# A change to a kernel

A Trainium2 kernel in raw Bass. Each change is traced through the code before it is run; then its result is given, and at the end why.

## The inputs

From the reference program:

~~~python
kernel_name = 'mk_gnn_preln_d4_gnn_r32_c6fd5d'
~~~

The reference program's inputs, by name, type and shape:

~~~text
x: float32 [3125, 64]
src: int32 [103125]
dst: int32 [103125]
edge_attr_64: float32 [103125, 64]
edge_attr_64_n2: float32 [103125, 64]
edge_type_8: int32 [103125]
edge_weight: float32 [103125]
L0_gnn_W_self: float32 [2, 64, 64]
L0_gnn_W_neigh: float32 [2, 64, 64]
L0_gnn_b_neigh: float32 [2, 64]
L1_gnn_a_mu0: float32 [64]
L1_gnn_a_ls0: float32 [64]
L1_gnn_a_mu1: float32 [64]
L1_gnn_a_ls1: float32 [64]
L1_gnn_W0: float32 [64, 64]
L1_gnn_b0: float32 [64]
L1_gnn_W1: float32 [64, 64]
L1_gnn_b1: float32 [64]
L2_gnn_W1l: float32 [64, 320]
L2_gnn_b1l: float32 [320]
L2_gnn_W1r: float32 [64, 320]
L2_gnn_b1r: float32 [320]
L2_gnn_att1: float32 [5, 64]
L2_gnn_bias1: float32 [64]
L2_gnn_W2l: float32 [64, 320]
L2_gnn_b2l: float32 [320]
L2_gnn_W2r: float32 [64, 320]
L2_gnn_b2r: float32 [320]
L2_gnn_att2: float32 [5, 64]
L2_gnn_bias2: float32 [64]
L2_gnn_Wfc: float32 [64, 64]
L2_gnn_bfc: float32 [64]
L3_gnn_W1: float32 [8, 64, 64]
L3_gnn_Q1: float32 [8, 64, 4]
L3_gnn_K1: float32 [8, 64, 4]
L3_gnn_b1: float32 [64]
L3_gnn_W2: float32 [8, 64, 64]
L3_gnn_Q2: float32 [8, 64, 4]
L3_gnn_K2: float32 [8, 64, 4]
L3_gnn_b2: float32 [64]
~~~

## The kernel

This version passes the check below. Parts that the changes do not touch are left out, as marked.

~~~python
import concourse.bass as bass
from concourse import mybir
from concourse.alu_op_type import AluOpType as ALU
from contextlib import ExitStack
F32 = mybir.dt.float32
BF16 = mybir.dt.bfloat16
I32 = mybir.dt.int32
ACT = mybir.ActivationFunctionType
AX = mybir.AxisListType.X
P = 128
N = 3125
E = 103125
D = 64
# ... lines 14 to 20 left out
HALF = 8
U = 2 * HALF
TURNS = NCH // U
# ... lines 24 to 36 left out
def build(nc, io, out):
    ctx = ExitStack()
    with ctx:
# ... lines 40 to 53 left out
        stash_a = nc.dram_tensor("stash_a", [NG, P, HALF * (HA * D + HA)], F32, kind="Internal").ap()
# ... lines 55 to 103 left out
        with st:
# ... lines 105 to 146 left out
            with nc.Block() as block:
# ... lines 148 to 195 left out
                def _(pool):
# ... lines 197 to 207 left out
                    for t in range(NT):
                        for h in range(2):
                            pool.indirect_dma_start(
                                got[:, t, h, :, :].rearrange("p a k -> p (a k)"), None,
                                meta.rearrange("r a k -> r (a k)"),
                                bass.IndirectOffsetOnAxis(ridx[:, h, t:t + 1], 0)).then_inc(s_got, 16)
# ... lines 214 to 230 left out
                def _(act):
                    act.wait_ge(s_rowsT, 1)
                    nc.scalar.activation(rows7[:, :, :], ps_row[0:NT, 0:2 * P].rearrange("t (k c) -> t k c", k=2),
                                         ACT.Copy).then_inc(s_rowsC, 1)
                    for a in range(NREC):
                        act.wait_ge(s_slotT, a + 1)
                        dest = rec[:, :, a, :] if a in (SRC, SRC_TYPE, BLOCK) else rec[:, :, a, :].bitcast(F32)
                        nc.scalar.activation(dest, ps_turn[:, a % 2, 0:NS].rearrange("p (g e) -> p g e", e=HALF), ACT.Copy).then_inc(s_slotC, 1)
                    act.wait_ge(s_x, 16 * 39)
                    for k in (1, 3):
                        last = nc.scalar.activation(e_ls[:, k, :], e_ls[:, k, :], ACT.Exp)
                    last.then_inc(s_slotC, 1)
# ... lines 243 to 352 left out
                    def _(act):
                        norm(act, None, "scalar", tiles)
                    @block.vector
                    def _(dve):
                        norm(None, dve, "vector", tiles)
            n_norm[0] += 1
        class Counted:
            def __init__(self, name, credit=0):
                self.sem, self.base, self.credit = sem(name), 0, credit
            def at(self, n):
                return self.base + self.credit + n
            def over(self, n):
                self.base += self.credit + n
        staged = [Counted(f"staged_{h}") for h in range(2)]
        gathered = [Counted(f"gathered_{j}") for j in range(U)]
        stashed = [Counted(f"stashed_{h}", 16) for h in range(2)]
        loaded = [Counted(f"loaded_{h}") for h in range(2)]
        attr_loaded = [Counted(f"attr_loaded_{j}") for j in range(U)]
        msg_made = Counted("messages_made")
# ... lines 372 to 380 left out
        sp_seen = sem("sp_saw_stash")
# ... lines 382 to 386 left out
        def stage_half(sp, stage, i, h, others=()):
            sp.wait_ge(chunk_done.sem, chunk_done.at((i - 1) * U + HALF * (h + 1)))
            for c in others:
                sp.sem_inc(sp_seen, 1)
                sp.wait_ge(c.sem, c.at(16 * i))
                sp.sem_inc(sp_seen, 1)
            sp.dma_start(stage[:, h, :, :].rearrange("p a e -> p (a e)"),
                         slots[bass.ds(2 * i + h, 1), :, :].rearrange("o p r -> (o p) r")).then_inc(staged[h].sem, 16)
        def gather_loop(pool, stage, G, width, table, field):
            with pool.Fori(0, TURNS) as i:
                for h in range(2):
                    pool.wait_ge(staged[h].sem, staged[h].at(16 * i + 16))
                    pool.sem_inc(pool_seen, 1)
                    for j in range(HALF * h, HALF * (h + 1)):
                        pool.indirect_dma_start(G[:, j, 0:width], None, table,
                                                bass.IndirectOffsetOnAxis(stage[:, h, field, j % HALF:j % HALF + 1], 0)
# ... lines 403 to 410 left out
        def sum_chunk(ps_sum, S, j, M, width, block):
            return nc.tensor.matmul(ps_sum[0:BN, bass.ds(block * P, width)], S[:, j, :], M,
# ... lines 413 to 422 left out
        def dense(cat, k, pieces, take, before=None, after=None, sp_program=None, between=None, pool_program=None):
            phase[0] += 1
            es = ExitStack()
            with es:
# ... lines 427 to 429 left out
                with nc.Block() as block:
                    @block.vector
                    def _(dve):
                        if before is not None:
                            before(dve)
                        dve.sem_inc(dense_ready.sem, 1)
                        for b in range(NB):
                            dve.wait_ge(multiplied_b.sem, multiplied_b.at(b + 1))
                            take(dve, b, ps_o[0:BN, b % 2, :, :]).then_inc(taken_b.sem, 1)
                            if between is not None:
                                between(dve, b)
                        if after is not None:
                            dve.wait_ge(taken_b.sem, taken_b.at(NB))
                            after(dve)
                    @block.tensor
                    def _(pe):
                        pe.wait_ge(dense_ready.sem, dense_ready.at(1))
                        def turn(b):
                            if b >= 2:
                                pe.wait_ge(copied_b.sem, copied_b.at(b - 1))
                            nc.tensor.transpose(ps_t[0:k, b % 2, 0:BN], cat[:, b, :], ident[0:BN, 0:BN]).then_inc(turned_b.sem, 1)
                        turn(0)
                        for b in range(NB):
                            if b + 1 < NB:
                                turn(b + 1)
# ... lines 455 to 462 left out
                    def _(act):
                        for b in range(NB):
                            act.wait_ge(turned_b.sem, turned_b.at(b + 1))
                            if b >= 2:
                                act.wait_ge(multiplied_b.sem, multiplied_b.at(b - 1))
                            nc.scalar.activation(catT[0:k, b % 2, 0:BN], ps_t[0:k, b % 2, 0:BN], ACT.Copy).then_inc(copied_b.sem, 1)
                    if sp_program is not None:
                        @block.sync
                        def _(sp):
                            sp_program(sp)
                    if pool_program is not None:
                        @block.gpsimd
                        def _(pool):
                            pool_program(pool)
                dense_ready.over(1)
                for c in (turned_b, copied_b, multiplied_b, taken_b):
                    c.over(NB)
# ... lines 480 to 488 left out
                def _(sp):
                    sp.dma_start(node_table.rearrange("(b p) f -> p b f", p=BN), tile).then_inc(written, 16)
                    sp.wait_ge(written, 16)
        def weighted_sums(SUM, hist):
            phase[0] += 1
            es = ExitStack()
            with es:
                stage = sb("stage", [P, 2, R, HALF], I32, es)
                stage_f = stage[:, :, :, :].bitcast(F32)
                G = sb("gathered_rows", [P, U, D], F32, es)
                M = sb("messages", [P, U, D + 1], F32, es)
# ... lines 500 to 508 left out
                with nc.Block() as block:
                    @block.sync
                    def _(sp):
                        with sp.Fori(0, TURNS) as i:
                            for h in range(2):
                                stage_half(sp, stage, i, h)
                        if hist:
                            sp.wait_ge(hist_made, 1)
                            sp.dma_start(hist_dram.rearrange("(h l) -> l h", l=P), HIST[:, :],
                                         allow_slow_non_contiguous=True).then_inc(hist_stored, 16)
                            sp.wait_ge(hist_stored, 16)
                            sp.dma_start(deg_out[:, :], hist_dram[0:N].rearrange("(b p) -> p b", p=BN),
                                         allow_slow_non_contiguous=True).then_inc(hist_loaded, 16)
                            sp.wait_ge(hist_loaded, 16)
                    @block.gpsimd
                    def _(pool):
                        gather_loop(pool, stage, G, D, node_table, SRC)
                    @block.scalar
                    def _(act):
                        with act.Fori(0, TURNS) as i:
                            for h in range(2):
                                act.wait_ge(staged[h].sem, staged[h].at(16 * i + 16))
                                for j in range(HALF * h, HALF * (h + 1)):
                                    act.wait_ge(gathered[j].sem, gathered[j].at(16 * i + 16))
                                    nc.scalar.activation(M[:, j, 0:D], G[:, j, :], ACT.Copy,
                                                         scale=stage_f[:, h, WEIGHT, j % HALF:j % HALF + 1]).then_inc(msg_made.sem, 1)
                    @block.vector
                    def _(dve):
                        v = nc.vector
                        v.memset(zero[:, :], 0.0)
                        v.memset(M[:, :, D:D + 1], 1.0).then_inc(ready, 1)
                        with dve.Fori(0, TURNS) as i:
                            for h in range(2):
                                dve.wait_ge(staged[h].sem, staged[h].at(16 * i + 16))
# ... lines 543 to 555 left out
                    def _(pe):
# ... lines 557 to 560 left out
                        with pe.Fori(0, TURNS) as i:
                            for j in range(U):
                                h = j // HALF
                                if j % HALF == 0:
                                    pe.wait_ge(staged[h].sem, staged[h].at(16 * i + 16))
                                    pe.sem_inc(pe_seen, 1)
# ... lines 567 to 573 left out
                                pe.wait_ge(msg_made.sem, msg_made.at(i * U + j + 1))
                                sum_chunk(ps_sum, S, j, M[:, j, :], D + 1, at[j % 4]).then_inc(chunk_done.sem, 1)
                        nc.tensor.matmul(ps_hist[:, 0:1], zero[:, 0:P], zero[:, 0:1], start=False, stop=True,
                                         skip_group_check=True).then_inc(finished, 1)
                for c in (*staged, *gathered):
                    c.over(16 * TURNS)
                msg_made.over(NCH)
                onehot_made.over(2 * TURNS)
                chunk_done.over(NCH)
        def attribute_sums(SUM, attr):
            phase[0] += 1
            es = ExitStack()
            with es:
                stage = sb("stage", [P, 2, R, HALF], I32, es)
                stage_f = stage[:, :, :, :].bitcast(F32)
                G = sb("gathered_rows", [P, U, 2 * D], F32, es)
# ... lines 590 to 594 left out
                with nc.Block() as block:
                    @block.sync
                    def _(sp):
                        with sp.Fori(0, TURNS) as i:
                            for h in range(2):
                                stage_half(sp, stage, i, h)
                                for q in range(0, HALF, 4):
                                    first = nc.values_load_multi_w_load_instructions(
                                        rows[0:1, 1, bass.ds(i * U + HALF * h + q, 4)], engines=[mybir.EngineType.SP],
                                        min_val=0, max_val=E - 1, skip_runtime_bounds_check_because="clipped to E - 1")[1]
                                    for k in range(4):
                                        j = HALF * h + q + k
                                        sp.dma_start(A[:, j, :], attr[bass.ds(first[k], C), :]).then_inc(attr_loaded[j].sem, 16)
                    @block.gpsimd
                    def _(pool):
                        gather_loop(pool, stage, G, D, node_table, SRC)
                    @block.vector
                    def _(dve):
                        v = nc.vector
                        v.memset(zero[:, :], 0.0).then_inc(ready, 1)
                        with dve.Fori(0, TURNS) as i:
                            for h in range(2):
                                dve.wait_ge(staged[h].sem, staged[h].at(16 * i + 16))
                                make_onehots(nc.vector, stage_f, S, h).then_inc(onehot_made.sem, 1)
                                for j in range(HALF * h, HALF * (h + 1)):
                                    dve.wait_ge(gathered[j].sem, gathered[j].at(16 * i + 16))
                                    dve.wait_ge(attr_loaded[j].sem, attr_loaded[j].at(16 * i + 16))
                                    v.tensor_tensor(G[:, j, D:2 * D], G[:, j, 0:D], A[:, j, :], ALU.mult).then_inc(msg_made.sem, 1)
# ... lines 623 to 625 left out
                    def _(pe):
# ... lines 627 to 629 left out
                        with pe.Fori(0, TURNS) as i:
                            for j in range(U):
                                h = j // HALF
                                if j % HALF == 0:
                                    pe.wait_ge(staged[h].sem, staged[h].at(16 * i + 16))
                                    pe.sem_inc(pe_seen, 1)
# ... lines 636 to 639 left out
                                pe.wait_ge(msg_made.sem, msg_made.at(i * U + j + 1))
                                sum_chunk(ps_sum, S, j, G[:, j, :], 2 * D, at[j % 4]).then_inc(chunk_done.sem, 1)
                        nc.tensor.matmul(ps_sum[:, 6 * BANK + 3 * P:7 * BANK], zero[:, 0:P], zero[:, 0:P], start=False, stop=True,
                                         skip_group_check=True).then_inc(finished, 1)
                for c in (*staged, *gathered, *attr_loaded):
                    c.over(16 * TURNS)
                msg_made.over(NCH)
                onehot_made.over(2 * TURNS)
                chunk_done.over(NCH)
# ... lines 649 to 655 left out
            has = sb("has", [BN, NB], F32, ls)
# ... lines 657 to 685 left out
            has = sb("has", [BN, NB], F32, ls)
# ... lines 687 to 690 left out
                def _(dve):
                    v = nc.vector
                    link(v.tensor_scalar(norm_of[:, 0, :], deg_out[:, :], 1.0, None, ALU.max))
                    v.tensor_scalar(norm_of[:, 1, :], deg_in[:, :], 1.0, None, ALU.max).then_inc(roots, 1)
                    dve.wait_ge(roots, 2)
                    link(v.reciprocal(norm_of[:, :, :], norm_of[:, :, :]))
                    for k, deg in enumerate((deg_out, deg_in)):
                        link(v.tensor_scalar(has[:, :], deg[:, :], 0.0, None, ALU.is_gt))
                        link(v.tensor_tensor(norm_of[:, k, :], norm_of[:, k, :], has[:, :], ALU.mult))
                    link(v.tensor_tensor(H[:, :, :], H[:, :, :], bcd(norm_of[:, 0, :]), ALU.mult))
                @block.scalar
                def _(act):
                    act.wait_ge(roots, 1)
                    nc.scalar.activation(norm_of[:, :, :], norm_of[:, :, :], ACT.Sqrt).then_inc(roots, 1)
# ... lines 705 to 728 left out
                def _(act):
                    nc.scalar.activation(H[:, :, :], H[:, :, :], ACT.Exp).then_inc(exps, 1)
                @block.vector
                def _(dve):
                    v = nc.vector
                    dve.wait_ge(exps, 1)
                    link(v.tensor_reduce(red[:, :], H[:, :, :], AX, ALU.add))
                    link(v.reciprocal(red[:, :], red[:, :]))
                    link(v.tensor_tensor(H[:, :, :], H[:, :, :], bcd(red[:, :]), ALU.mult))
                    link(v.tensor_tensor(X[:, :, :], X[:, :, :], H[:, :, :], ALU.add))
# ... lines 739 to 742 left out
        def segments_phase():
            phase[0] += 1
            es = ExitStack()
            with es:
# ... lines 747 to 757 left out
                with nc.Block() as block:
                    @block.vector
                    def _(dve):
# ... lines 761 to 782 left out
                        dve.sem_inc(links_made, 1)
# ... lines 784 to 786 left out
                        dve.sem_inc(masks_made, 1)
# ... lines 788 to 807 left out
                    def _(sp):
                        sp.wait_ge(masks_made, 1)
                        sp.dma_start(masks_dram, masks[:, :, :, :].rearrange("p m t c -> p (m t c)")).then_inc(masks_stored, 16)
                        sp.dma_start(row_masks_dram, row_m[:, :, :].rearrange("p m c -> p (m c)")).then_inc(masks_stored, 16)
                        sp.wait_ge(masks_stored, 32)
# ... lines 813 to 824 left out
        def softmax_phase(SCORE, heads, leaky, with_self):
            phase[0] += 1
            es = ExitStack()
            with es:
                masks = sb("masks", [P, 4, NS], F32, es)
                row_m = sb("row_masks", [HA, 6, NS], F32, es)
                A = sb("scores", [P, heads, NS], F32, es)
                AS = sb("self_scores", [P, heads, NS], F32, es) if with_self else None
                W = sb("running", [P, heads, NS], F32, es)
                B = sb("running_back", [P, heads, NS], F32, es)
                row = sb("row", [heads, NS], F32, es)
                carry = sb("carry", [heads, NS], F32, es)
# ... lines 837 to 839 left out
                fields = [(A, h) for h in range(heads)] + [(AS, h) for h in range(heads) if with_self]
# ... lines 841 to 843 left out
                with nc.Block() as block:
                    @block.sync
                    def _(sp):
                        sp.dma_start(masks[:, :, :].rearrange("p m c -> p (m c)"), masks_dram).then_inc(sm_masks_in.sem, 16)
                        sp.dma_start(row_m[:, :, :].rearrange("p m c -> p (m c)"), row_masks_dram).then_inc(sm_masks_in.sem, 16)
                        sp.wait_ge(sm_masks_in.sem, sm_masks_in.at(32))
                    @block.tensor
                    def _(pe):
# ... lines 852 to 857 left out
                        for n, (tile, at) in enumerate(rounds):
                            pe.wait_ge(sm_ends_made.sem, sm_ends_made.at(n + 1))
                            for t in range(NT):
                                last = nc.tensor.transpose(ps_r[0:heads, t * P:(t + 1) * P], by_chunk(tile)[:, :, t, at], ident[:, :])
                            last.then_inc(sm_ends_turned.sem, 1)
                            pe.wait_ge(sm_carry_made.sem, sm_carry_made.at(n + 1))
                            for t in range(NT):
                                last = nc.tensor.transpose(ps_c[:, t * heads:(t + 1) * heads], carry[:, t * P:(t + 1) * P],
                                                           ident[0:heads, 0:heads])
# ... lines 867 to 875 left out
                    def _(act):
                        for n, (tile, h) in enumerate(fields):
                            act.wait_ge(sm_turned_in.sem, sm_turned_in.at(n + 1))
                            nc.scalar.activation(tile[:, h, :], ps_t[:, n % 2, 0:NS], ACT.Copy).then_inc(sm_copied_in.sem, 1)
                        for n, tile in enumerate((A, AS) if with_self else (A,)):
                            act.wait_ge(sm_exp_asked.sem, sm_exp_asked.at(n + 1))
                            nc.scalar.activation(tile[:, :, :], tile[:, :, :], ACT.Exp).then_inc(sm_exp_made.sem, 1)
                        for n in range(len(fields)):
                            act.wait_ge(sm_turned_out.sem, sm_turned_out.at(n + 1))
                            nc.scalar.activation(SCORE[:, :, n], ps_t[:, n % 2, 0:NS], ACT.Copy).then_inc(sm_copied_out.sem, 1)
                    @block.vector
                    def _(dve):
# ... lines 888 to 890 left out
                        def from_left(out_t, in_t, mask, op0, op1, start):
                            for h in range(heads):
                                last = v.tensor_tensor_scan(out_t[:, h, :], masks[:, mask, :], in_t[:, h, :], start, op0, op1)
                            link(last)
                        def from_right(out_t, in_t):
                            for h in range(heads):
                                last = v.tensor_tensor_scan(out_t[:, h, back], masks[:, PEN_R, back], in_t[:, h, back], FAR, ALU.add, ALU.max)
                            link(last)
                        def carries(to_right, mask, link_mask, op0, op1, start):
                            n = done[0] = done[0] + 1
                            dve.sem_inc(sm_ends_made.sem, 1)
                            dve.wait_ge(sm_ends_turned.sem, sm_ends_turned.at(n))
                            if to_right:
                                link(v.tensor_tensor_scan(row[:, :], row_m[0:heads, mask, :], ps_r[0:heads, 0:NS], start, op0, op1))
                                v.memset(carry[:, 0:1], start)
                                link(v.tensor_tensor(carry[:, 1:NS], row[:, 0:NS - 1], row_m[0:heads, link_mask, 1:NS], op0))
                            else:
                                link(v.tensor_tensor_scan(row[:, back], row_m[0:heads, mask, back], ps_r[0:heads, 0:NS][:, back], start, op0, op1))
                                v.memset(carry[:, NS - 1:NS], start)
                                link(v.tensor_tensor(carry[:, 0:NS - 1], row[:, 1:NS], row_m[0:heads, link_mask, 0:NS - 1], op0))
                            dve.sem_inc(sm_carry_made.sem, 1)
                            dve.wait_ge(sm_carry_turned.sem, sm_carry_turned.at(n))
                        def hand_over(tile, at, op):
                            ends = by_chunk(tile)[:, :, :, at]
                            link(v.tensor_tensor(ends, ends, ps_c[:, 0:NT * heads].rearrange("p (t h) -> p h t", h=heads), op))
# ... lines 916 to 930 left out
                        if with_self:
                            link(v.tensor_tensor(B[:, :, :], B[:, :, :], AS[:, :, :], ALU.max))
                        v.tensor_tensor(A[:, :, :], A[:, :, :], B[:, :, :], ALU.subtract).then_inc(sm_exp_asked.sem, 1)
                        if with_self:
# ... lines 935 to 942 left out
                        if with_self:
# ... lines 944 to 948 left out
                        if with_self:
                            link(v.tensor_tensor(AS[:, :, :], AS[:, :, :], B[:, :, :], ALU.mult))
                            link(v.tensor_tensor(AS[:, :, :], AS[:, :, :], masks[:, LAST, :].unsqueeze(1).to_broadcast([P, heads, NS]), ALU.mult))
                        dve.sem_inc(sm_out_made.sem, 1)
                sm_masks_in.over(32)
                sm_out_made.over(1)
                for c in (sm_turned_in, sm_copied_in, sm_turned_out, sm_copied_out):
                    c.over(len(fields))
                for c in (sm_exp_asked, sm_exp_made):
                    c.over(2 if with_self else 1)
                for c in (sm_ends_made, sm_ends_turned, sm_carry_made, sm_carry_turned):
                    c.over(len(rounds))
        mult_made = Counted("products_made")
        act_multiplied = Counted("products_of_scalar")
        folded = Counted("heads_folded")
        own_copied = Counted("own_shares_copied")
# ... lines 965 to 975 left out
        def stash_half(act, G, width, stash, i, h):
            for j in range(HALF * h, HALF * (h + 1)):
                act.wait_ge(gathered[j].sem, gathered[j].at(16 * i + 16))
            act.dma_start(stash[bass.ds(2 * i + h, 1), :, :].rearrange("o p r -> (o p) r"),
                          G[:, HALF * h:HALF * (h + 1), 0:width].rearrange("p c f -> p (c f)")).then_inc(stashed[h].sem, 16)
        def pair_scores(SCORE, XR, l):
            phase[0] += 1
            FA = HA * D
            GW = FA + HA
            PW = FA + 2 * HA
            es = ExitStack()
            with es:
                stage = sb("stage", [P, 2, R, HALF], I32, es)
                stage_f = stage[:, :, :, :].bitcast(F32)
                G = sb("gathered_rows", [P, U, GW], F32, es)
# ... lines 991 to 996 left out
                with nc.Block() as block:
                    @block.sync
                    def _(sp):
                        def stage_next(i, h):
                            sp.dma_start(stage[:, h, :, :].rearrange("p a e -> p (a e)"),
                                         slots[bass.ds(2 * i + h, 1), :, :].rearrange("o p r -> (o p) r")).then_inc(staged[h].sem, 16)
                        stage_next(0, 0)
                        stage_next(0, 1)
                        with sp.Fori(0, TURNS) as i:
                            for h in range(2):
                                for j in range(HALF * h, HALF * (h + 1)):
                                    sp.wait_ge(gathered[j].sem, gathered[j].at(16 * i + 16))
                                    sp.sem_inc(sp_seen, 1)
                                sp.dma_start(stash_a[bass.ds(2 * i + h, 1), :, :].rearrange("o p r -> (o p) r"),
                                             G[:, HALF * h:HALF * (h + 1), :].rearrange("p c f -> p (c f)")).then_inc(stashed[h].sem, 16)
                                sp.wait_ge(chunk_done.sem, chunk_done.at(i * U + HALF * (h + 1)))
                                sp.sem_inc(sp_seen, 1)
                                stage_next(i + 1, h)
                        for h in range(2):
                            sp.wait_ge(staged[h].sem, staged[h].at(16 * TURNS + 16))
                            sp.wait_ge(stashed[h].sem, stashed[h].at(16 * TURNS))
                    @block.gpsimd
                    def _(pool):
                        with pool.Fori(0, TURNS) as i:
                            for h in range(2):
                                pool.wait_ge(staged[h].sem, staged[h].at(16 * i + 16))
                                pool.sem_inc(pool_seen, 1)
                                pool.wait_ge(stashed[h].sem, stashed[h].at(16 * i))
                                pool.sem_inc(pool_seen, 1)
                                for j in range(HALF * h, HALF * (h + 1)):
                                    pool.indirect_dma_start(G[:, j, :], None, xl_table,
                                                            bass.IndirectOffsetOnAxis(stage[:, h, SRC, j % HALF:j % HALF + 1], 0)
                                                            ).then_inc(gathered[j].sem, 16)
                    @block.tensor
                    def _(pe):
# ... lines 1032 to 1037 left out
                        def turn(i, last_turn):
                            for h in range(2):
                                pe.wait_ge(staged[h].sem, staged[h].at(16 * i + 16))
                                pe.sem_inc(pe_seen, 1)
                                for q in range(HALF):
# ... lines 1043 to 1051 left out
                                    for k in range(3):
                                        last = nc.tensor.matmul(ps_Z[:, (j // 2) % 2, j % 2, 0:PW], ST[0:BN, j, :],
                                                                XR[:, k, bass.ds(at[q % 4] * PW, PW)], start=k == 0, stop=k == 2)
                                    if q % 2:
                                        last.then_inc(dest_made.sem, 1)
                                    if q in (5, 7) and not (last_turn and h):
# ... lines 1058 to 1060 left out
                        with pe.Fori(0, TURNS - 1) as i:
                            turn(i, False)
                        turn(TURNS - 1, True)
                    @block.scalar
                    def _(act):
# ... lines 1066 to 1072 left out
                        def turn(i, last_turn):
                            for p in range(8):
                                if not (last_turn and p == 7):
                                    keep_self(i, p + 1)
                                act.wait_ge(z_made.sem, z_made.at(8 * i + p + 1))
                                nc.scalar.activation(Z[:, p % 4, :, :], Z[:, p % 4, :, :], ACT.Relu, scale=1.0 - SLOPE).then_inc(leaky_made.sem, 1)
                                if p % 4 >= 2 and not (last_turn and p >= 4):
                                    copy_turned(act, ST, ps_T, i + p // 4, 1 - p // 4, p % 4 - 2)
# ... lines 1081 to 1083 left out
                        with act.Fori(0, TURNS - 1) as i:
                            turn(i, False)
                        turn(TURNS - 1, True)
                    @block.vector
                    def _(dve):
                        v = nc.vector
                        def onehots(i, h):
                            dve.wait_ge(staged[h].sem, staged[h].at(16 * i + 16))
                            make_onehots(nc.vector, stage_f, S, h).then_inc(onehot_made.sem, 1)
                        def add(i, p):
# ... lines 1094 to 1099 left out
                            v.tensor_tensor(Z[:, p % 4, :, :], G[:, j:j + 2, 0:FA], ps_Z[:, p % 2, :, 0:FA], ALU.add).then_inc(z_made.sem, 1)
                        def source_part(i, p):
                            i, h = i + p // 8, p % 8 // 4
                            half = slice(HALF * h, HALF * (h + 1))
                            dve.wait_ge(z_made.sem, z_made.at(8 * i + 4 * h + 4))
                            v.tensor_tensor(RED[:, half, 1, :], RED[:, half, 1, :], G[:, half, FA:GW], ALU.add).then_inc(chunk_done.sem, HALF)
                        def weigh(i, p):
                            i, p = i + p // 8, p % 8
                            dve.wait_ge(leaky_made.sem, leaky_made.at(8 * i + p + 1))
                            v.tensor_tensor(Z[:, p % 4, :, :], Z[:, p % 4, :, :],
                                            att_bc[:, l, :].unsqueeze(1).to_broadcast([P, 2, FA]), ALU.mult).then_inc(mult_made.sem, 1)
                        def reduce(i, p):
                            dve.wait_ge(scored.sem, scored.at(2 * (2 * i + p // 4 - 1)))
                            dve.wait_ge(mult_made.sem, mult_made.at(8 * i + p + 1))
                            v.tensor_reduce(RED[:, 2 * p:2 * p + 2, 0, :], Z[:, p % 4, :, :].rearrange("p c (h f) -> p c h f", f=D), AX, ALU.add).then_inc(reduced.sem, 1)
                        def score(i, h):
                            half = slice(HALF * h, HALF * (h + 1))
                            chunks = bass.ds(i * U + HALF * h, HALF)
                            dve.wait_ge(reduced.sem, reduced.at(8 * i + 4 * h + 4))
                            dve.wait_ge(chunk_done.sem, chunk_done.at(U * i + HALF * (h + 1)))
                            v.tensor_tensor(SCORE[:, chunks, 0:HA], RED[:, half, 0, :], RED[:, half, 1, :], ALU.add).then_inc(scored.sem, 1)
                            v.tensor_scalar(SCORE[:, chunks, HA:2 * HA], RED[:, half, 2, :], 1.0, None, ALU.mult).then_inc(scored.sem, 1)
                        def turn(i, last_turn):
                            for p in range(8):
                                if not (last_turn and p >= 6):
                                    add(i, p + 2)
                                reduce(i, p)
                                if not (last_turn and p == 7):
# ... lines 1128 to 1130 left out
                                if p % 4 == 3:
                                    if not last_turn:
# ... lines 1133 to 1140 left out
                        with dve.Fori(0, TURNS - 1) as i:
                            turn(i, False)
                        turn(TURNS - 1, True)
                for c in staged:
                    c.over(16 * TURNS + 16)
                for c in (*gathered, *stashed):
                    c.over(16 * TURNS)
                for c, n in ((onehot_made, 2 * TURNS), (chunk_done, NCH), (turned, 4 * TURNS), (turned_copied, 4 * TURNS), (dest_made, NCH // 2),
                             (z_made, NCH // 2), (self_kept, NCH // 2), (leaky_made, NCH // 2), (mult_made, NCH // 2), (reduced, NCH // 2),
                             (scored, 4 * TURNS)):
                    c.over(n)
        def relation_scores(SCORE, XQ):
            phase[0] += 1
            FR = D + HR
            es = ExitStack()
            with es:
                stage = sb("stage", [P, 2, R, HALF], I32, es)
                stage_f = stage[:, :, :, :].bitcast(F32)
                G = sb("gathered_rows", [P, U, FR], F32, es)
# ... lines 1160 to 1166 left out
                with nc.Block() as block:
                    @block.sync
                    def _(sp):
                        with sp.Fori(0, TURNS) as i:
                            for h in range(2):
                                stage_half(sp, stage, i, h, (stashed[h],))
                        for c in stashed:
                            sp.wait_ge(c.sem, c.at(16 * TURNS))
                    @block.gpsimd
                    def _(pool):
                        gather_loop(pool, stage, G, FR, rel_table, SRC_TYPE)
                    @block.tensor
                    def _(pe):
                        for c, n in ((chunk_done, U), (reduced, 4), (stashed[0], 16), (stashed[1], 16)):
                            nc.tensor.nop().then_inc(c.sem, n)
                        with pe.Fori(0, TURNS) as i:
                            for h in range(2):
                                pe.wait_ge(staged[h].sem, staged[h].at(16 * i + 16))
                                pe.sem_inc(pe_seen, 1)
                                pe.wait_ge(onehot_made.sem, onehot_made.at(2 * i + h + 1))
                                turn_onehots(pe, S, ps_T, h)
                                for q in range(HALF):
# ... lines 1189 to 1193 left out
                                    for k in range(3):
                                        last = nc.tensor.matmul(ps_Q[:, h, q * R * HR:(q + 1) * R * HR], ST[0:BN, j, :],
                                                                XQ[:, k, bass.ds(at[q % 4] * (R * HR), R * HR)], start=k == 0, stop=k == 2)
                                last.then_inc(dest_made.sem, 1)
                    @block.scalar
                    def _(act):
                        with act.Fori(0, TURNS) as i:
                            for h in range(2):
                                copy_turned(act, ST, ps_T, i, h, 0)
                                copy_turned(act, ST, ps_T, i, h, 1)
                                stash_half(act, G, FR, stash_r, i, h)
                    @block.vector
                    def _(dve):
                        v = nc.vector
                        link(v.memset(SCORE[:, NCH:NS, :], 0.0))
                        with dve.Fori(0, TURNS) as i:
                            for h in range(2):
                                dve.wait_ge(staged[h].sem, staged[h].at(16 * i + 16))
# ... lines 1212 to 1215 left out
                                dve.wait_ge(dest_made.sem, dest_made.at(2 * i + h + 1))
                                v.tensor_tensor(PQ[:, h, :, :, :], ps_Q[:, h, 0:HALF * R * HR].rearrange("p (c r h) -> p c r h", r=R, h=HR),
                                                T1[:, h, :, :].unsqueeze(3).to_broadcast([P, HALF, R, HR]), ALU.mult).then_inc(mult_made.sem, 1)
                                dve.wait_ge(mult_made.sem, mult_made.at(2 * i + h + 1))
                                v.tensor_reduce(RED[:, h, :, :], PQ[:, h, :, :, :].rearrange("p c r h -> p c h r"), AX, ALU.add).then_inc(reduced.sem, 1)
                                for j in range(HALF * h, HALF * (h + 1)):
                                    dve.wait_ge(gathered[j].sem, gathered[j].at(16 * i + 16))
                                dve.wait_ge(reduced.sem, reduced.at(2 * i + h + 1))
                                v.tensor_tensor(SCORE[:, bass.ds(i * U + HALF * h, HALF), :], RED[:, h, :, :],
                                                G[:, HALF * h:HALF * (h + 1), D:FR], ALU.add).then_inc(chunk_done.sem, HALF)
                for c in (*staged, *gathered, *stashed):
                    c.over(16 * TURNS)
                for c, n in ((onehot_made, 2 * TURNS), (chunk_done, NCH), (turned, 4 * TURNS), (turned_copied, 4 * TURNS), (dest_made, 2 * TURNS),
                             (leaky_made, 2 * TURNS), (mult_made, 2 * TURNS), (reduced, 2 * TURNS)):
                    c.over(n)
        def shared_sums(SUM, SCORE, heads, width, stash, with_self):
            phase[0] += 1
            out_w = D + (heads if with_self else 0)
            es = ExitStack()
            with es:
                stage = sb("stage", [P, 2, R, HALF], I32, es)
                stage_f = stage[:, :, :, :].bitcast(F32)
                G = sb("kept_rows", [P, U, width], F32, es)
                S = sb("onehots", [P, U, BN], F32, es)
                M = sb("messages", [P, U, out_w], F32, es)
                PR = sb("products", [P, 2, HALF, heads, D], F32, es) if with_self else None
                SH = sb("shares_half", [P, 2, HALF, 2 * heads], F32, es) if with_self else None
                DH = heads - 2
                zero = sb("zero_bank", [P, BANK], F32, es)
                ps_sum = pb("ps_sum", [P, 7 * BANK], F32, es)
                ready, finished = (once(x) for x in ("set_up", "loop_over"))
# ... lines 1247 to 1257 stand in the diff
                        v.memset(zero[:, :], 0.0).then_inc(ready, 1)
                        with dve.Fori(0, TURNS) as i:
                            for h in range(2):
                                n = 2 * i + h + 1
                                half = slice(HALF * h, HALF * (h + 1))
                                share = SCORE[:, bass.ds(i * U + HALF * h, HALF), :]
                                dve.wait_ge(staged[h].sem, staged[h].at(16 * i + 16))
                                make_onehots(nc.vector, stage_f, S, h).then_inc(onehot_made.sem, 1)
# ... lines 1266 to 1277 stand in the diff
                                                    share.unsqueeze(3).to_broadcast([P, HALF, heads, D // heads]), ALU.mult).then_inc(msg_made.sem, 1)
# ... lines 1279 to 1290 stand in the diff
                                for h in range(2):
                                    act.wait_ge(chunk_done.sem, chunk_done.at((i - 1) * U + HALF * (h + 1)))
                                    nc.scalar.activation(SH[:, h, :, :], SCORE[:, bass.ds(i * U + HALF * h, HALF), :], ACT.Copy).then_inc(shares_kept.sem, 1)
                                    act.wait_ge(shares_kept.sem, shares_kept.at(2 * i + h + 1))
                                    act.wait_ge(loaded[h].sem, loaded[h].at(16 * i + 16))
                                    for q in range(HALF):
                                        for k in range(DH, heads):
                                            nc.scalar.activation(PR[:, h, q, k, :], G[:, HALF * h + q, k * D:(k + 1) * D], ACT.Copy,
                                                                 scale=SH[:, h, q, k:k + 1]).then_inc(act_multiplied.sem, 1)
                    @block.tensor
                    def _(pe):
                        nc.tensor.nop().then_inc(chunk_done.sem, U)
                        pe.wait_ge(ready, 1)
                        zero_sums(ps_sum, zero, 7)
                        with pe.Fori(0, TURNS) as i:
                            for h in range(2):
                                pe.wait_ge(staged[h].sem, staged[h].at(16 * i + 16))
                                pe.sem_inc(pe_seen, 1)
                                for q in range(HALF):
                                    j = HALF * h + q
                                    if q % 4 == 0:
                                        at = load_blocks(stage[:, h], q)
                                    if q == 0:
                                        pe.wait_ge(onehot_made.sem, onehot_made.at(2 * i + h + 1))
                                        pe.wait_ge(msg_made.sem, msg_made.at(2 * i + h + 1))
                                        if with_self:
                                            pe.wait_ge(own_copied.sem, own_copied.at(2 * i + h + 1))
                                    last = sum_chunk(ps_sum, S, j, M[:, j, :], out_w, at[q % 4])
                                    if with_self:
                                        last = sum_chunk(ps_sum, S, j, PR[:, h, q, heads - 1, :], D, at[q % 4])
# ... lines 1321 to 1328 stand in the diff
                    for c in (mult_made, folded, own_copied, shares_kept):
                        c.over(2 * TURNS)
                    act_multiplied.over(2 * NCH)
        segments_phase()
        norm_phase()
        for l in range(2):
            FA = HA * D
            GW = FA + HA
            PW = FA + 2 * HA
            ls = ExitStack()
            with ls:
                phase[0] += 1
                SCORE = sb("score", [P, NS, 2 * HA], F32, ls)
                xs = ExitStack()
                with xs:
                    XR = sb("xr_parts", [BN, 3, NB * PW], BF16, xs)
                    BG = 5
                    xt = ExitStack()
                    with xt:
                        XLg = sb("xl", [BN, 2, BG, GW], F32, xt)
                        XRg = sb("xr", [BN, 2, BG, PW], F32, xt)
                        TMP = sb("own_z", [BN, BG, FA], F32, xt)
                        WA = sb("weights_att", [D, 2, GW], F32, xt)
                        BA = sb("biases_att", [BN, 2, GW], F32, xt)
                        xl_stored, own_made, high_made, high_off, mid_made, mid_off, low_made = (once(x) for x in (
                            "xl_stored", "own_scores_made", "high_parts_made", "high_parts_off", "mid_parts_made", "mid_parts_off", "low_parts_made"))
                        def parts(k, g):
                            return XR[:, k, g * BG * PW:(g + 1) * BG * PW].rearrange("p (b f) -> p b f", f=PW)
                        def before(dve):
                            v = nc.vector
                            for k in range(2):
                                for wide, given, n in ((WA, w2, D), (BA, bc_big, BN)):
# ... lines 1361 to 1375 left out
                        def between(dve, b):
# ... lines 1377 to 1389 left out
                            dve.sem_inc(own_made, 1)
# ... lines 1391 to 1427 left out
                        def _(sp):
                            sp.dma_start(XL[:, :, :], xl_table.rearrange("(b p) f -> p b f", p=BN)).then_inc(xl_back, 16)
                        @block.vector
                        def _(dve):
                            v = nc.vector
                            link(v.tensor_scalar(lone[:, :], deg_in[:, :], 0.0, None, ALU.is_equal))
                            link(v.tensor_tensor(SUM[:, :, D:], SUM[:, :, D:], lone[:, :].unsqueeze(2).to_broadcast([BN, NB, HA]), ALU.add))
                            dve.wait_ge(xl_back, 16)
                            link(v.tensor_tensor(XL[:, :, 0:FA].rearrange("p b (h f) -> p b h f", f=D), XL[:, :, 0:FA].rearrange("p b (h f) -> p b h f", f=D),
                                                 SUM[:, :, D:].unsqueeze(3).to_broadcast([BN, NB, HA, D]), ALU.mult))
                            link(v.tensor_reduce(own[:, :, :], XL[:, :, 0:FA].rearrange("p b (h f) -> p b f h", f=D), AX, ALU.add))
                            link(v.tensor_tensor(own[:, :, :], own[:, :, :], SUM[:, :, 0:D], ALU.add))
                            link(v.tensor_scalar(own[:, :, :], own[:, :, :], 1.0 / HA, None, ALU.mult))
                            link(v.tensor_tensor(own[:, :, :], own[:, :, :], bcn(bc_n[:, 4 + l, :]), ALU.add))
                            link(v.tensor_scalar(H[:, :, :], own[:, :, :], 0.0, None, ALU.max))
# ... lines 1443 to 1451 left out
        for l in range(2):
            FR = D + HR
            ls = ExitStack()
            with ls:
                phase[0] += 1
                SCORE = sb("score", [P, NS, HR], F32, ls)
                xs = ExitStack()
                with xs:
                    XQ = sb("query_parts", [BN, 3, NB * R * HR], BF16, xs)
                    xt = ExitStack()
                    with xt:
# ... lines 1463 to 1472 left out
                        def after(dve, rel_made=rel_made, XQ=XQ, Q3=Q3):
                            dve.sem_inc(rel_made, 1)
# ... lines 1475 to 1492 left out
                    def _(dve):
                        v = nc.vector
                        link(v.tensor_tensor(H[:, :, :], SUM[:, :, :], bcn(bc_n[:, 7 + l, :]), ALU.add))
                        if l == 0:
                            link(v.tensor_scalar(H[:, :, :], H[:, :, :], 0.0, None, ALU.max))
                        else:
                            link(v.tensor_tensor(X[:, :, :], X[:, :, :], H[:, :, :], ALU.add))
# ... lines 1500 to 1502 left out
            def _(sp):
                sp.dma_start(out.rearrange("(b p) f -> p b f", p=BN), X[:, :, :]).then_inc(s_out, 16)
                sp.wait_ge(s_out, 16)
# ... lines 1506 to 1529 left out
~~~

## The check

Each version is built for the chip and then run in the instruction-level simulator with its race detector on. The run must end, and the outputs must be finite and agree with the reference within bounds. A version can fail by a data race, a semaphore race, a deadlock, NaN or inf, wrong values, a read of memory that it has not written, or a refusal by the build. The simulator fills memory that was never written with NaN and refuses most reads of bytes that still belong to an earlier tile.

## Change 1, to the kernel above

~~~diff
--- before.py
+++ after.py
@@ -1247,11 +1247,26 @@
                 with nc.Block() as block:
                     @block.sync
                     def _(sp):
+                        def load_rows(i, h):
+                            sp.dma_start(G[:, HALF * h:HALF * (h + 1), :].rearrange("p c f -> p (c f)"),
+                                         stash[bass.ds(2 * i + h, 1), :, :].rearrange("o p r -> (o p) r")).then_inc(loaded[h].sem, 16)
+                        if with_self:
+                            load_rows(0, 0)
+                            load_rows(0, 1)
                         with sp.Fori(0, TURNS) as i:
                             for h in range(2):
                                 stage_half(sp, stage, i, h)
-                                sp.dma_start(G[:, HALF * h:HALF * (h + 1), :].rearrange("p c f -> p (c f)"),
-                                             stash[bass.ds(2 * i + h, 1), :, :].rearrange("o p r -> (o p) r")).then_inc(loaded[h].sem, 16)
+                                if with_self:
+                                    sp.wait_ge(mult_made.sem, mult_made.at(2 * i + h + 1))
+                                    sp.sem_inc(sp_seen, 1)
+                                    sp.wait_ge(act_multiplied.sem, act_multiplied.at(2 * HALF * (2 * i + h + 1)))
+                                    sp.sem_inc(sp_seen, 1)
+                                    load_rows(i + 1, h)
+                                else:
+                                    load_rows(i, h)
+                        if with_self:
+                            for h in range(2):
+                                sp.wait_ge(loaded[h].sem, loaded[h].at(16 * TURNS + 16))
                     @block.vector
                     def _(dve):
                         v = nc.vector
@@ -1266,12 +1281,14 @@
                                 dve.wait_ge(loaded[h].sem, loaded[h].at(16 * i + 16))
                                 if with_self:
                                     dve.wait_ge(chunk_done.sem, chunk_done.at((i - 1) * U + HALF * (h + 1)))
-                                    v.tensor_scalar(M[:, half, D:out_w], share[:, :, heads:2 * heads], 1.0, None, ALU.mult).then_inc(own_copied.sem, 1)
                                     v.tensor_tensor(PR[:, h, :, 0:DH, :], G[:, half, 0:DH * D].rearrange("p c (h f) -> p c h f", f=D),
                                                     share[:, :, 0:DH].unsqueeze(3).to_broadcast([P, HALF, DH, D]), ALU.mult).then_inc(mult_made.sem, 1)
+                                    v.tensor_scalar(M[:, half, D:out_w], share[:, :, heads:2 * heads], 1.0, None, ALU.mult).then_inc(own_copied.sem, 1)
                                     dve.wait_ge(mult_made.sem, mult_made.at(n))
                                     dve.wait_ge(act_multiplied.sem, act_multiplied.at(2 * HALF * n))
                                     v.tensor_tensor(PR[:, h, :, 0:2, :], PR[:, h, :, 0:2, :], PR[:, h, :, 2:4, :], ALU.add).then_inc(folded.sem, 1)
+                                    dve.wait_ge(folded.sem, folded.at(n))
+                                    v.tensor_tensor(M[:, half, 0:D], PR[:, h, :, 0, :], PR[:, h, :, 1, :], ALU.add).then_inc(msg_made.sem, 1)
                                 else:
                                     v.tensor_tensor(M[:, half, :].rearrange("p c (h f) -> p c h f", h=heads),
                                                     G[:, half, 0:D].rearrange("p c (h f) -> p c h f", h=heads),
@@ -1279,12 +1296,6 @@
                         dve.wait_ge(finished, 1)
                         link(v.tensor_copy(SUM[:, :, :], sums(ps_sum, out_w)))
                     if with_self:
-                        @block.gpsimd
-                        def _(pool):
-                            with pool.Fori(0, TURNS) as i:
-                                for h in range(2):
-                                    pool.wait_ge(folded.sem, folded.at(2 * i + h + 1))
-                                    nc.gpsimd.tensor_tensor(M[:, HALF * h:HALF * (h + 1), 0:D], PR[:, h, :, 0, :], PR[:, h, :, 1, :], ALU.add).then_inc(msg_made.sem, 1)
                         @block.scalar
                         def _(act):
                             with act.Fori(0, TURNS) as i:
@@ -1321,8 +1332,10 @@
                                     last.then_inc(chunk_done.sem, 1)
                         nc.tensor.matmul(ps_sum[:, 6 * BANK + 3 * P:7 * BANK], zero[:, 0:P], zero[:, 0:P], start=False, stop=True,
                                          skip_group_check=True).then_inc(finished, 1)
-                for c in (*staged, *loaded):
+                for c in staged:
                     c.over(16 * TURNS)
+                for c in loaded:
+                    c.over(16 * (TURNS + with_self))
                 for c, n in ((onehot_made, 2 * TURNS), (msg_made, 2 * TURNS), (chunk_done, NCH)):
                     c.over(n)
                 if with_self:
~~~

### Trace

1. The diff, hunk by hunk.
 - Sync program of `shared_sums`: adds `load_rows`, two loads before the loop, waits on `mult_made` and `act_multiplied`, `load_rows(i + 1, h)` in the loop, and a closing wait on `loaded[h]`. It touches `G`, `stash` and `sp_seen`.
 - Vector program: `own_copied` write moves behind the `PR` product; a `folded` wait and the sum into `M[:, half, 0:D]` with `msg_made` are added.
 - The gpsimd block that made that sum is removed.
 - Bookkeeping: `loaded` now advances by `16 * (TURNS + with_self)`.

2. Are the `G` overwrites ordered after its readers? In the attention case `G` half `h` is read by the vector product (slots `0:DH`, then `mult_made`) and by the scalar copies (`k in range(DH, heads)`, two per chunk, then `act_multiplied`). Per half the scalar engine adds 8 x 2 = 16 = `2 * HALF`. At i=0, h=0 sync waits for `mult_made` 1 and `act_multiplied` 16. At h=1 it waits for 2 and 32. At i=1, h=0 it waits for 3 and 48. Both engines work through the halves in order, so these counts cover every reader of the half about to be replaced. Both increments hang on the engine instructions. Closed by the two new waits.

3. Can `loaded[h]` be met by a mixture of two DMAs? Load 0 is issued before the loop. Load 1 of the same half follows `mult_made` for turn 0, and the vector engine reached that only after `loaded[h]` at 16. So at most one load per half is in flight. The Trainium skill's DMA page asks for one semaphore per in-flight slot, and each half has its own. The waits at 16, 32, ..., `16 * TURNS` therefore have one meaning each. The extra load brings `16 * TURNS + 16`, which sync awaits before the block ends, and `over(16 * (TURNS + with_self))` matches. With `with_self` false the old count stands.

4. Does the earlier first load read the stash too soon? `pair_scores` ends with sync waiting for `stashed[h].at(16 * TURNS)` on both halves, so real stash rows have landed before its block ends. The lines between the calls are left out, but nothing printed rewrites `stash_a` there.

5. Vector order. At turn i the engine waits `chunk_done.at((i - 1) * U + HALF * (h + 1))`, so PE has finished with `M` and `PR` of this half from the turn before. It then writes `PR[..., 0:DH]`, the `own_copied` columns, waits `mult_made.at(n)` and `act_multiplied.at(16 n)`, folds slots 2:4 into 0:2, and adds. Does the last add see the fold? The VectorE page warns that its drain does not make a same-engine read safe, but `dve.wait_ge(folded.sem, folded.at(n))` stands between them. The add's operands lie in SBUF and start on partition 0, so they are legal for the vector engine.

6. What went with the gpsimd block? Its wait on `folded` reappears in the vector program. Its read of `PR` slots 0 and 1 is now a vector read; the next overwrite of those slots follows `chunk_done`, which PE raises after `msg_made`, raised by that read. The scalar engine's next write of slot 3 also waits on `chunk_done`. PE's read of `M` waits for both `msg_made` and `own_copied`, which together cover columns `0:out_w`. All closed.

7. Is there a cycle? At i=0, h=0 sync stages, then waits for `mult_made` 1. That needs `staged[0]`, `loaded[0]` and the credit in `chunk_done` from PE's first nop; all are already issued. `act_multiplied` 16 needs only `loaded[0]` and the same credit. Then sync loads row 2 and stages half 1. At i=1, h=0 `stage_half` waits for `chunk_done` of turn 0's first half, which needs `msg_made` 1, and the vector engine makes it without any sync step ahead. A middle trip repeats this. No cycle appears.

8. The last trip. At i = `TURNS - 1`, `load_rows(i + 1, h)` reads `stash[bass.ds(2 * TURNS + h, 1), ...]`, that is rows `2 * TURNS` and `2 * TURNS + 1`. Who writes those rows? The writer of `stash_a` is `sp.dma_start(stash_a[bass.ds(2 * i + h, 1), ...]` with i from 0 to `TURNS - 1`; its highest row is `2 * TURNS - 1`. The guard that would skip the last load is absent: the call sits unconditionally under `if with_self`.

9. Does anything close that? `stash_a` is `[NG, P, ...]`, kind `Internal`, and the value of `NG` is in left-out lines. If `NG` is `2 * TURNS`, the access leaves the tensor. If `NG` counts the padded slots (`NCH:NS` exists as a tail), the rows are inside the tensor but no printed line fills them. The similar `stage_next(i + 1, h)` in `pair_scores` reads `slots`, another tensor, so it says nothing about whether the stash rows are written. Layer 2 reuses the same rows and leaves the tail unwritten as well.

10. Does the loaded content reach an output? No: the extra rows land in `G` and no engine reads them before the closing wait. Values and sums are therefore unaffected. The fault lies in the DMA's read itself: the check names a read of memory that the version has not written, and never-written memory holds NaN. Whether such a dead copy out of DRAM is objected to rests on the simulator; a left-out initialisation of the tail could also save it.

11. Weighing. Ordering, counts, legality and progress all close. The one open place is the read of stash rows `2 * TURNS` and `2 * TURNS + 1`, which occurs on every schedule, and comes first at the end of the first attention layer's sum. The forecast is a failure by reading unwritten or out-of-range stash rows, held with moderate confidence since the rows are never consumed.

Verdict before the run: it reads memory that it has not written, or goes out of bounds (chance of passing: 38 in 100).

### Result

The version produced NaN or inf.

~~~text
NonfiniteError: stash_a has 332800 nan elements, 100%
~~~

## Trying a fix

Steps 8 and 9 found this fault. One `stash_a` row holds 332800 = 128 x 8 x 325 elements, which makes `HA` 5. A 100% NaN row matches row `2 * TURNS`, first read by the last `load_rows(i + 1, h)`. Skipping that load is the repair.

~~~diff
--- before.py
+++ after.py
@@ -1254,8 +1254,10 @@
                             load_rows(0, 0)
                             load_rows(0, 1)
-                        with sp.Fori(0, TURNS) as i:
+                        def turn(i, last_turn):
                             for h in range(2):
                                 stage_half(sp, stage, i, h)
-                                if with_self:
+                                if not with_self:
+                                    load_rows(i, h)
+                                elif not last_turn:
                                     sp.wait_ge(mult_made.sem, mult_made.at(2 * i + h + 1))
                                     sp.sem_inc(sp_seen, 1)
@@ -1263,9 +1265,7 @@
                                     sp.sem_inc(sp_seen, 1)
                                     load_rows(i + 1, h)
-                                else:
-                                    load_rows(i, h)
-                        if with_self:
-                            for h in range(2):
-                                sp.wait_ge(loaded[h].sem, loaded[h].at(16 * TURNS + 16))
+                        with sp.Fori(0, TURNS - 1) as i:
+                            turn(i, False)
+                        turn(TURNS - 1, True)
                     @block.vector
                     def _(dve):
@@ -1333,8 +1333,6 @@
                         nc.tensor.matmul(ps_sum[:, 6 * BANK + 3 * P:7 * BANK], zero[:, 0:P], zero[:, 0:P], start=False, stop=True,
                                          skip_group_check=True).then_inc(finished, 1)
-                for c in staged:
+                for c in (*staged, *loaded):
                     c.over(16 * TURNS)
-                for c in loaded:
-                    c.over(16 * (TURNS + with_self))
                 for c, n in ((onehot_made, 2 * TURNS), (msg_made, 2 * TURNS), (chunk_done, NCH)):
                     c.over(n)
~~~

The highest row loaded becomes `2 * TURNS - 1`, which `pair_scores` wrote. Each half gets `TURNS` loads, so `over(16 * TURNS)` fits, and the vector engine's own waits cover the last one. The peeled trip passes plain integers, as `load_rows(0, 0)` already does, and still stages and, without `with_self`, still loads. The remaining risk is a later fault hidden by the NaN stop; the trace's ordering holds on recount, so a pass is likely. Chance of passing: 90 in 100.

The patched version passed the check.

The run confirms the cause and that nothing behind it fails; the patched version was not run on a chip. The patch cures the fault by removing the read, keeps the load ahead on all other trips and gives up the two extra loads, the last trip's waits ahead of them and the closing waits. Filling rows `2 * TURNS` and `2 * TURNS + 1` should also satisfy the check, provided that both lie inside `stash_a`, whose `NG` is left out; that was not run. In the cause, "the last `load_rows(i + 1, h)`" reads row `2 * TURNS + 1`; the last trip's h = 0 call reads `2 * TURNS`.

## Why change 1 failed

The rule comes from the check: a plain DMA must not read elements of an `Internal` float tensor that the version never wrote, even when nobody consumes the copy. Before the change the load used i itself, so its highest row was the highest that `pair_scores` had stashed. By the code the two extra rows would not change a chip's outputs, since no engine reads them from `G`; not run on a chip.

The trace in hindsight. The forecast was right about the cause: steps 8 and 9 decided it. The checker stopped at the first of the two rows.

Step 9's doubt is settled for row `2 * TURNS`: the message reports a NaN row of `stash_a` and no access out of bounds, and no left-out line fills that row. Step 10's open question, whether a dead copy is objected to, is settled as well: it is.

Steps 2 and 3 hold on recount: 16 scalar increments per half, and `16 * TURNS + 16` for `loaded` in the failing version. The patched version needs only `16 * TURNS`. Its pass also bears out the ordering that steps 2 to 7 found closed.

To carry over. When a load is moved one trip ahead in a loop, work out its index on the last trip and compare it with the highest row that the producer wrote; the simulator objects to an unwritten source even if nobody consumes the copy.
